# A change to a kernel

A Trainium2 kernel in raw Bass. Each change is traced through the code before it is run; then its result is given, and at the end why.

## The inputs

From the reference program:

~~~python
kernel_name = 'mk_xattn_ffn_d1_seqx_r4_1a51a3'
~~~

The reference program's inputs, by name, type and shape:

~~~text
x: float32 [4, 512, 512]
ctx_2048: float32 [4, 512, 512]
L0_xattn_Wh: float32 [4, 128, 128]
L0_xattn_wg_w: float32 [512, 512]
L0_xattn_wo_w: float32 [512, 512]
L0_xattn_gn_gamma: float32 [512]
L0_xattn_gn_beta: float32 [512]
L0_ffn_Wg: float32 [16, 512]
L0_ffn_W1: float32 [16, 352, 512]
L0_ffn_W3: float32 [16, 352, 512]
L0_ffn_W2: float32 [16, 512, 352]
L0_ffn_Ws1: float32 [704, 512]
L0_ffn_Ws3: float32 [704, 512]
L0_ffn_Ws2: float32 [512, 704]
~~~

## The kernel

This version passes the check below. Parts that the changes do not touch are left out, as marked.

~~~python
from contextlib import ExitStack
import concourse.bass as bass
from concourse import mybir
ALU = mybir.AluOpType
ACT = mybir.ActivationFunctionType
F32 = mybir.dt.float32
F32R = mybir.dt.float32r
BF16 = mybir.dt.bfloat16
I32 = mybir.dt.int32
U32 = mybir.dt.uint32
AX = mybir.AxisListType.X
P = 128
B, S, D = 4, 512, 512
H, HD = 4, 128
KT = D // P
ST = S // P
Q = 32
NQ = P // Q
TOK = B * S
NT = TOK // P
E, G, TOPG, TOPK = 16, 4, 2, 4
EG = E // G
INTER = 352
IC = 3
N_SHARED = 2
XR = 4
XG = 4
# ... lines 28 to 31 left out
WCOL = W13 + IC * D
NR = TOK * TOPK // P + E
# ... lines 34 to 48 left out
def pipeline(eng, tiles, parts, ramp=2, ring=2, each_pass=None):
    most = max(a for a, _ in parts)
    least = min(a for a, _ in parts)
    lo = min(max(0, ramp - least), tiles)
    hi = max(lo, tiles - max(0, most))
    hi -= (hi - lo) % ring
    def peeled(s):
        for ahead, fn in parts:
            t = s + ahead
            if 0 <= t < tiles:
                fn(t, t % ring, t // ring)
    for s in range(-max(0, most), lo):
        peeled(s)
    if hi > lo:
        with eng.Fori(0, (hi - lo) // ring) as j:
            if each_pass:
                each_pass(j)
            for u in range(ring):
                for ahead, fn in parts:
                    t = lo + u + ahead
# ... lines 69 to 85 stand in the diff
        while at < lo:
            peeled(at)
            at += 1
        if hi > lo:
            with eng.Fori(0, (hi - lo) // ring) as j:
# ... lines 91 to 100 stand in the diff
        at += 1
def xattn_moe(nc, x, heads, wg, wo, gn, wr, wexp, tables, qdecay, out):
    outer = ExitStack()
    with outer:
        def psum(name, shape, dt):
            return outer.enter_context(nc.psum_tensor(name, shape, dt))
        def sem(name):
            return outer.enter_context(nc.semaphore(name))
        def keep(name, shape, dt):
            return outer.enter_context(nc.sbuf_tensor(name, shape, dt))
# ... lines 111 to 115 left out
        with ExitStack() as parts:
            q_hi = parts.enter_context(nc.sbuf_tensor("q_hi", [P, B, S], F32R))
            q_lo = parts.enter_context(nc.sbuf_tensor("q_lo", [P, B, S], F32R))
            parts.enter_context(nc.sbuf_tensor("raw_keep", [P, WCOL - 2 * B * S + KT * D], F32))
# ... lines 120 to 127 left out
        with ExitStack() as early:
            def sb1(name, shape, dt):
                return early.enter_context(nc.sbuf_tensor(name, shape, dt))
# ... lines 131 to 143 left out
        with ExitStack() as routing:
            routing.enter_context(nc.sbuf_tensor("whi_first", [P, WCOL], F32))
            def sb4(name, shape, dt):
                return routing.enter_context(nc.sbuf_tensor(name, shape, dt))
# ... lines 148 to 157 left out
        with ExitStack() as late:
            late.enter_context(nc.sbuf_tensor("heads_keep", [P, KT * D + B * S + 2 * HCOL + AT_COL + HD + H * S + B + 2 * D], F32))
# ... lines 160 to 167 left out
        with ExitStack() as mid:
            def sb2(name, shape, dt):
                return mid.enter_context(nc.sbuf_tensor(name, shape, dt))
# ... lines 171 to 190 left out
        def sb3(name, shape, dt):
            return keep(name, shape, dt)
        xg = sb3("xg", [P, XG, D], F32)
        xhi = sb3("xhi", [P, 2, KT * P], F32R)
        xlo = sb3("xlo", [P, 2, KT * P], F32R)
        top8 = sb3("top8", [P, NT, 8], F32)
        top8f = sb3("top8f", [P, NT, 8], F32)
# ... lines 198 to 205 stand in the diff
        sloti = sb3("sloti", [P, NT * TOPK], I32)
        tabf = sb3("tabf", [1, NRP + E + 1 + NL], F32)
        order = sb3("order", [1, NRP + E + 1 + NL], I32)
        packf = sb3("packf", [1, NR // XG], F32)
        packed = sb3("packed", [1, NR // XG], I32)
# ... lines 211 to 216 stand in the diff
        ps = psum("ps", [P, 8, 512], F32)
        gate_d = nc.dram_tensor("gate_d", [TOK, D], F32, kind="Internal").ap()
# ... lines 219 to 224 stand in the diff
        x_loaded = [sem(f"x_loaded{r}") for r in range(XR)]
        cbf_ready, zero_ready, zeroed, y_zeroed = sem("cbf_ready"), sem("zero_ready"), sem("zeroed"), sem("y_zeroed")
        s1_stats, s1_aggr, s1_std, s1_rstd, s1_xn = (sem(f"s1_{n}") for n in ("stats", "aggr", "std", "rstd", "xn"))
        s1_tr = sem("s1_tr")
# ... lines 229 to 248 left out
        b_tr, b_xT, r_mm, r_ready = (sem(n) for n in ("b_tr", "b_xT", "r_mm", "r_ready"))
        xn_stored = [sem(f"xn_stored{r}") for r in range(XR)]
        rt, rt_low, rt_exp, rt_sel, rt_mm, rt_slots, rt_done = (sem(n) for n in ("rt", "rt_low", "rt_exp", "rt_sel", "rt_mm", "rt_slots", "rt_done"))
        raw_loaded = [sem(f"raw_loaded{p}") for p in range(2)]
        first_hi, first_lo, w_hi = (sem(n) for n in ("first_hi", "first_lo", "w_hi"))
        w13_ready, w2_ready = sem("w13_ready"), sem("w2_ready")
        xg_loaded = [sem(f"xg_loaded{r}") for r in range(XG)]
        x_tr = sem("x_tr")
# ... lines 257 to 262 stand in the diff
        scat_loaded = [sem(f"scat_loaded{r}") for r in range(XR)]
        scattered = [sem(f"scattered{r}") for r in range(XR)]
        gathered = [sem(f"gathered{r}") for r in range(GR)]
        comb = sem("comb")
# ... lines 267 to 272 left out
        def hold(eng, sem, value):
            if type(value) is not int:
                value = eng.snap(eng.to_reg(value))
            eng.wait_ge(c_loaded, 16)
            eng.wait_ge(sem, value)
# ... lines 278 to 280 left out
        def _(sp):
# ... lines 282 to 299 left out
            sp.dma_start(gn_sb[:, :, :], gn[None, :, :].to_broadcast([P, 2, D])).then_inc(w3_loaded, 16)
            sp.dma_start(wr_sb[:, :, :], wr.rearrange("(k p) n -> p k n", p=P)).then_inc(w3_loaded, 16)
            sp.wait_ge(zero_ready, 1)
            for c in range(NR // 8):
                sp.dma_start(xslot_d[c * 8 * P:(c + 1) * 8 * P, :].rearrange("(p r) n -> p r n", p=P),
                             zero[:, None, :].to_broadcast([P, 8, D])).then_inc(zeroed, 16)
            for c in range(NT * TOPK // 8, NR // 8):
                sp.dma_start(yslot_d[c * 8 * P:(c + 1) * 8 * P, :].rearrange("(p r) n -> p r n", p=P),
                             zero[:, None, :].to_broadcast([P, 8, D])).then_inc(y_zeroed, 16)
# ... lines 309 to 318 left out
            def store_xn(t, r, turn):
                sp.wait_ge(xn_ready, t + 1)
                sp.dma_start(rows(xn_d, t), xr[:, r, :]).then_inc(xn_stored[r], 16)
            def load_tile(base, src):
                def fn(t, r, turn):
                    sp.wait_ge(x_tr, base + t + 1)
                    blocks = rows(src, t).rearrange("(c i) (q n) -> i q c n", i=Q, q=NQ)
                    for q in range(NQ):
                        sp.dma_start(xg[q * Q:(q + 1) * Q, r, :].rearrange("i (c n) -> i c n", c=NQ),
                                     blocks[:, q, :, :]).then_inc(xg_loaded[r], 16)
                return fn
            def first_tiles(t, p, half):
                if 8 <= t < 8 + XG:
                    sp.wait_ge(gated, XG)
# ... lines 333 to 341 left out
            def store_y(t, r, turn):
                p = r % 2
                sp.wait_ge(y_out, 2 + NT + t + 1)
                sp.dma_start(rows(yslot_d, t), ysb[:, p, :]).then_inc(y_stored[p], 16)
            def store_out(t, r, turn):
                sp.wait_ge(y_out, 2 + NT + NR + t + 1)
                sp.wait_ge(comb, TOPK * (t + 1))
                sp.dma_start(rows(out, r * ST + turn), x1[:, t, :]).then_inc(out_stored[r % 2], 16)
            def load_scat(t, r, turn):
                if type(t) is not int or t >= XR:
                    sp.wait_ge(scattered[r], 16 * TOPK * turn)
                sp.dma_start(scat[:, r, :], rows(xn_d, t)).then_inc(scat_loaded[r], 16)
            pipeline(sp, NT, [(XG, next_tile), (3, load_scat)], ring=XG)
            sp.wait_ge(zeroed, 16 * (NR // 8))
            sp.wait_ge(rt_done, 1)
            def load_slots(t, r, turn):
                if type(t) is int and t < NL:
                    landed = sp.value_load(order[0:1, NRP + E + 1 + t:NRP + E + 2 + t], min_val=16 * TOPK, max_val=16 * TOPK * (NT // XR))
                    for i in range(XR):
                        hold(sp, scattered[i], landed)
                elif type(t) is int and t == NL:
# ... lines 363 to 371 stand in the diff
        def _(pool):
            def load_head(h):
                pool.wait_ge(s_mm, ST * (h - 1))
# ... lines 375 to 391 left out
            def at_remainder(h, j):
                blk = slice(AT_OFF[j], AT_OFF[j] + S - P * j)
                pool.wait_ge(at_high, ST * h + j + 1)
                pool.tensor_tensor(at_lo[:, blk], at_sb[:, blk], at_hi[:, blk].bitcast(F32), ALU.subtract).then_inc(at_rest, 1)
            def ctx_remainder(h):
                for b in range(B):
                    cols = slice(b * S, (b + 1) * S)
                    pool.wait_ge(c_high, B * h + b + 1)
                    pool.tensor_tensor(ctx_lo[:, cols], head_in[:, h % 2, cols], ctx_hi[:, cols].bitcast(F32), ALU.subtract).then_inc(c_rest, 1)
            def q_remainder(h):
                for b in range(B):
                    pool.wait_ge(q_high, B * h + b + 1)
                    pool.tensor_tensor(q_lo[:, b, :], q_sb[:, b, :], q_hi[:, b, :].bitcast(F32), ALU.subtract).then_inc(q_rest, 1)
            def first_gates():
# ... lines 406 to 408 left out
                pool.tensor_tensor(gate_gamma, gin[:, 0, :], gn_sb[:, 0, :], ALU.mult).then_inc(gate_affine, 1)
                pool.tensor_tensor(gate_beta, gin[:, 0, :], gn_sb[:, 1, :], ALU.mult).then_inc(gate_affine, 1)
                pool.sem_inc(o_gamma, 1)
                pool.sem_inc(o_beta, 1)
            def wo_remainder(h):
                pool.wait_ge(wo_high, h + 1)
                pool.tensor_tensor(wo_lo[:, h, :], wo_sb[:, h, :], wo_hi[:, h, :].bitcast(F32), ALU.subtract).then_inc(wo_low, 1)
# ... lines 416 to 432 left out
            pool.dma_start(raw[:, 0, :], wexp[0, :, :]).then_inc(raw_loaded[0], 16)
            def split(o, p, half, before):
                up, down = slice(0, W13), slice(W13, WCOL)
                hold(pool, raw_loaded[p], 16 * (half + 1))
                hold(pool, mm1, 2 + before)
                pool.tensor_copy(whi[:, p, up], raw[:, p, up]).then_inc(w_hi, 1)
                hold(pool, w_hi, 2 * o - 3)
                pool.tensor_tensor(wlo[:, p, up], raw[:, p, up], whi[:, p, up].bitcast(F32), ALU.subtract).then_inc(w13_ready, 1)
                hold(pool, mm2, before)
                pool.tensor_copy(whi[:, p, down], raw[:, p, down]).then_inc(w_hi, 1)
                hold(pool, w_hi, 2 * o - 2)
                pool.tensor_tensor(wlo[:, p, down], raw[:, p, down], whi[:, p, down].bitcast(F32), ALU.subtract).then_inc(w2_ready, 1)
            def next_raw(o, p):
                hold(pool, w13_ready, o + 1)
                hold(pool, w2_ready, o + 1)
                pool.dma_start(raw[:, p, :], wexp[bass.ds(o + 2, 1), :, :].rearrange("a p n -> p (a n)")).then_inc(raw_loaded[p], 16)
            def affine(t, p, half):
                hold(pool, o_normed, t + 1)
                pool.tensor_tensor(o_sb[:, bass.ds(t, 1), :], o_sb[:, bass.ds(t, 1), :], gn_sb[:, 0:1, :], ALU.mult).then_inc(o_gamma, 1)
                hold(pool, o_gamma, t + 1)
                pool.tensor_tensor(o_sb[:, bass.ds(t, 1), :], o_sb[:, bass.ds(t, 1), :], gn_sb[:, 1:2, :], ALU.add).then_inc(o_beta, 1)
            def first_low(t):
                pool.wait_ge(first_hi, t + 1)
                at = slice(t * PIECE, (t + 1) * PIECE)
                pool.tensor_tensor(wlo[:, 0, at], raw[:, 0, at], whi[:, 0, at].bitcast(F32), ALU.subtract).then_inc(first_lo, 1)
                if t == W13 // PIECE:
                    pool.wait_ge(first_lo, t + 1)
                    pool.sem_inc(w13_ready, 1)
            for t in range(1, NT):
                if t == B:
                    pool.wait_ge(wo_low, KT)
                    pool.wait_ge(o_mm, ST * H)
                    pool.dma_start(raw[:, 1, :], wexp[1, :, :]).then_inc(raw_loaded[1], 16)
# ... lines 466 to 470 left out
            pool.wait_ge(first_lo, NT)
            pool.sem_inc(w2_ready, 1)
            pool.wait_ge(gated, NT)
# ... lines 474 to 479 stand in the diff
            pool.wait_ge(zeroed, 16 * (NR // 8))
            for t in range(NT):
                if t == XR:
                    pool.wait_ge(rt_slots, 2)
                pool.wait_ge(mm1, 2 + (min(t + 2, NT) if t else 1))
# ... lines 485 to 493 left out
            pool.wait_ge(rt_done, 1)
            def tiles_through(o):
                return pool.value_load(order[0:1, bass.ds(o + NRP - 2, 1)], min_val=NT, max_val=NT + NR)
            def set_and_next(o, p, half):
                split(o + 2, p, half + 1, tiles_through(o + 2))
                if type(o) is int and o == 0:
                    pool.wait_ge(first_lo, 2 * NT)
                    pool.dma_start(raw[:, 1, :], wexp[3, :, :]).then_inc(raw_loaded[1], 16)
# ... lines 502 to 509 left out
            for t in range(NT):
                if 1 <= t < GR:
                    pool.wait_ge(gathered[t - 1], 16 * TOPK)
                if t >= GR:
                    pool.wait_ge(mm1, 2 + NT + NR + t - 2)
                    pool.wait_ge(comb, TOPK * (t - GR + 1))
# ... lines 516 to 520 left out
        def _(act):
            act.sem_inc(s1_gate, 2)
            act.sem_inc(y_out, 2)
# ... lines 524 to 526 left out
            def wg_split(ks):
                for k in ks:
                    act.wait_ge(w1_loaded[k], 16)
                    act.activation(wg_hi[:, k, :], wg_sb[:, k, :], ACT.Copy).then_inc(wg_high, 1)
# ... lines 531 to 538 left out
            def evac_1(t, p, half):
                act.wait_ge(s1_tr, XR + t + 1)
                act.wait_ge(s1_mm, t + 1)
                act.activation(xn_hi[:, p, :, :], ps[:, p, :], ACT.Copy).then_inc(s1_xT, 1)
# ... lines 543 to 571 left out
            def head(h, p, half):
# ... lines 573 to 578 left out
                for j in range(ST):
# ... lines 580 to 583 left out
                    if j == 1:
                        act.wait_ge(sum_mm, h + 1)
                        act.wait_ge(o_ready, ST * h)
                        act.activation(v_sum, ps[:, 6, :], ACT.Copy).then_inc(sum_ready, 1)
# ... lines 588 to 623 left out
            def first_high(slot):
                def fn(t, p, half):
                    if slot and type(t) is int and t == 0:
                        act.wait_ge(raw_loaded[1], 16)
                    act.activation(whi[:, slot, bass.ds(t * PIECE, PIECE)], raw[:, slot, bass.ds(t * PIECE, PIECE)], ACT.Copy).then_inc(first_hi, 1)
                return fn
            def evac_a(t, p, half):
# ... lines 631 to 633 left out
                act.activation(xT[:, p, :, :], ps[:, p, :], ACT.Copy).then_inc(a_xT, 1)
            std_o(0)
            act.sem_inc(o_normed, 1)
# ... lines 637 to 644 left out
            def evac_b(t, p, half):
                act.wait_ge(b_tr, t + 1)
                if type(t) is not int or t >= 2:
                    act.wait_ge(r_mm, t - 1)
                act.activation(xT2[:, p, :, :], ps[:, 4 + p, :], ACT.Copy).then_inc(b_xT, 1)
            def std_3(t, p, half):
                act.wait_ge(l_aggr, t + 1)
# ... lines 652 to 657 stand in the diff
                return fn
            def x_high(base):
                def fn(t, p, half):
                    act.wait_ge(x_tr, XG + base + t + 1)
                    act.wait_ge(mm1, base + t + 1)
                    act.activation(xhi[:, p, :], ps[:, p, :], ACT.Copy).then_inc(x_hi, 1)
                return fn
            def keep_tile(t, p):
                act.wait_ge(r_mm, t + 1)
                act.activation(logits[:, bass.ds(t, 1), :], ps[:, 6 + p:7 + p, 0:E], ACT.Copy).then_inc(r_ready, 1)
# ... lines 668 to 676 left out
            pipeline(act, NT, [(1, evac_on), (4, norm_ahead), (0, std_late), (0, std_3), (-2, evac_b_on), (0, first_high(0)), (-3, keep_logits), (0, early)])
            act.activation(sg[:, 0:1], const[:, C_EPS:C_EPS + 1], ACT.Silu).then_inc(warm, 1)
# ... lines 679 to 681 left out
            x_high(0)(1, 1, 0)
            keep_tile(NT - 2, 0)
            keep_tile(NT - 1, 1)
            act.wait_ge(warm, 2)
# ... lines 686 to 697 stand in the diff
            def x_high_on(t, p, half):
                if type(t) is not int or t >= 2:
                    x_high(0)(t, p, half)
            def silu_on(t, p, half):
                if type(t) is not int or t >= 1:
                    silu_g(0)(t, p, half)
            def second_high(t, p, half):
# ... lines 705 to 707 left out
                    if 0 <= i < NT:
                        first_high(1)(i, p, half)
            def exponents(t, p, half):
                if type(t) is int and t == 5:
# ... lines 712 to 720 stand in the diff
            pe.sem_inc(s1_mm, 2)
            pe.sem_inc(mm1, 2)
            pe.wait_ge(zero_ready, 1)
            for i in range(3):
                pe.matmul(ps[:, 7, :], zero[:, 0:P], zero[:, :], start=True, stop=True)
            pe.wait_ge(c_loaded, 16)
            def transposes(dst, src, n, done):
                for k in range(n):
                    mm = pe.transpose(dst[:, k * P:(k + 1) * P], src[:, k * P:(k + 1) * P], ident)
                mm.then_inc(done, 1)
# ... lines 731 to 870 left out
            def router(t, r, turn):
# ... lines 872 to 875 left out
                elif t == 0:
                    pe.wait_ge(o_ready, ST * H)
                for k in range(KT):
                    mm = pe.matmul(ps[:, 6 + p, 0:E], xT2[:, p, k, :], wr_sb[:, k, :], start=(k == 0), stop=(k == KT - 1))
                mm.then_inc(r_mm, 1)
# ... lines 881 to 897 stand in the diff
                            c = (2 * k + m) * INTER
                            xh, xl = xhi[:, p, k * P:(k + 1) * P], xlo[:, p, k * P:(k + 1) * P]
                            wh, wl = whi[:, a, c:c + INTER], wlo[:, a, c:c + INTER]
                            pe.matmul(ps[:, 2 + m, 0:INTER], xh, wh, start=(k == 0), stop=False)
                            pe.matmul(ps[:, 2 + m, 0:INTER], xh, wl, start=False, stop=False)
                            mm = pe.matmul(ps[:, 2 + m, 0:INTER], xl, wh, start=False, stop=(k == KT - 1))
                    if 1 in halves:
                        mm.then_inc(mm1, 1)
                return fn
            def first(t, place):
# ... lines 908 to 930 left out
            def down(base, which):
                def fn(t, r, turn):
                    p = r % 2
# ... lines 934 to 947 stand in the diff
                        mm = pe.matmul(ps[:, 5 + p, :], hl, wh, start=False, stop=(k == IC - 1))
                    mm.then_inc(mm2, 1)
                return fn
            def tr_h(base):
                def fn(t, p, half):
                    if base == 0 and type(t) is int and t == 0:
# ... lines 954 to 960 stand in the diff
                words[:] = [pe.value_load(packed[0:1, bass.ds(j + i, 1)], min_val=0, max_val=32 ** XG - 1) for i in range(2)]
            def routed(t, entry):
                if type(t) is int:
                    need = pe.value_load(order[0:1, t:t + 1], min_val=2, max_val=E + 1)
                else:
                    need = words[entry // XG] // 32 ** (entry % XG) % 32
                return bass.ds((need + 1) % 2, 1), need
            def last(t, place):
                return 1, NW
            def up_on(t, r, turn):
                if type(t) is int and t == 1:
                    up(0, first, (1,))(t, r, turn)
# ... lines 973 to 983 stand in the diff
                p = r % 2
                hold(dve, x_loaded[r], 16 * (turn + 1))
                dve.bn_stats(st1[:, p, :], xq[:, r, :]).then_inc(s1_stats, 1)
                hold(dve, s1_stats, t + 1)
                dve.bn_aggr(mv1[:, p, :], st1[:, p, :]).then_inc(s1_aggr, 1)
            def norm_1(t, r, turn):
# ... lines 990 to 993 left out
                dve.tensor_scalar(xq[:, r, :], xq[:, r, :], mv1[:, p, 0:1], sd1[:, p, 1:2], ALU.subtract, ALU.mult).then_inc(s1_xn, 1)
            def low_1(t, r, turn):
# ... lines 996 to 999 left out
                dve.tensor_tensor(xn_lo[:, p, :, :], ps[:, p, :].rearrange("p (k n) -> p k n", k=KT),
                                  xn_hi[:, p, :, :].bitcast(F32), ALU.subtract).then_inc(s1_xlo, 1)
            def wg_rest(k):
                dve.wait_ge(wg_high, k + 1)
                dve.tensor_tensor(wg_lo[:, k, :], wg_sb[:, k, :], wg_hi[:, k, :].bitcast(F32), ALU.subtract).then_inc(wg_low, 1)
# ... lines 1005 to 1021 left out
            dve.sem_inc(x_tr, XG)
# ... lines 1023 to 1027 left out
            def queries(h):
                dve.wait_ge(s_mm, ST * h)
                for b in range(B):
                    dve.wait_ge(q_mm, B * h + b + 1)
                    dve.tensor_tensor(q_sb[:, b:b + 1, :], ps[:, q_bank(h, b):q_bank(h, b) + 1, :], qdec[:, h:h + 1, :], ALU.mult).then_inc(q_ready, 1)
# ... lines 1033 to 1036 left out
            def scores(h):
                for j in range(ST):
                    dve.wait_ge(s_abs, ST * h + j + 1)
                    blk = at_sb[:, AT_OFF[j]:AT_OFF[j] + S - P * j]
                    dve.tensor_scalar(blk, blk, 1.0, 0.0, ALU.subtract, ALU.max).then_inc(at_max, 1)
# ... lines 1042 to 1105 left out
            last = H - 1
# ... lines 1107 to 1131 left out
            def second_low(t):
                dve.wait_ge(first_hi, NT + t + 1)
                at = slice(t * PIECE, (t + 1) * PIECE)
                dve.tensor_tensor(wlo[:, 1, at], raw[:, 1, at], whi[:, 1, at].bitcast(F32), ALU.subtract).then_inc(first_lo, 1)
# ... lines 1136 to 1144 left out
            def norm_x2(t, r, turn):
# ... lines 1146 to 1149 left out
                if type(t) is not int or t >= 2:
                    dve.wait_ge(b_tr, t - 1)
                if type(t) is not int or t >= XR:
                    dve.wait_ge(xn_stored[r], 16 * turn)
                dve.tensor_scalar(xr[:, r:r + 1, :], x1[:, bass.ds(t, 1), :], mv1[:, p, 0:1], sd1[:, p, 1:2],
                                  ALU.subtract, ALU.mult).then_inc(xn_ready, 1)
# ... lines 1156 to 1160 left out
            def h_mult(base):
                def fn(t, p, half):
                    dve.wait_ge(silu, base + t + 1)
                    dve.wait_ge(h_tr, base + t)
                    dve.tensor_tensor(hx[:, 0:INTER], ps[:, 3, 0:INTER], sg[:, :], ALU.mult).then_inc(h_ready, 1)
                return fn
            def x_turn(base):
                def fn(t, r, turn):
                    p = r % 2
                    dve.wait_ge(xg_loaded[r], 16 * NQ * (base // XG + turn + 1))
                    if base or type(t) is not int or t >= 2:
                        dve.wait_ge(x_lo, base + t - 1)
                    dve.transpose(ps[:, p, :], xg[:, r, :].rearrange("p (c k j) -> p k c j", c=NQ, k=KT)).then_inc(x_tr, 1)
                return fn
            def x_low(base):
                def fn(t, r, turn):
                    p = r % 2
                    dve.wait_ge(x_hi, base + t + 1)
# ... lines 1179 to 1188 stand in the diff
                dve.wait_ge(mm2, base + t + 1)
                dve.tensor_tensor(x1[:, bass.ds(t, 1), :], x1[:, bass.ds(t, 1), :], ps[:, 5 + p:6 + p, :], ALU.add).then_inc(y_out, 1)
              return fn
            mine = gsc[:, :, :, None].to_broadcast([P, NT, G, G])
# ... lines 1193 to 1210 left out
            def r_groups(q):
# ... lines 1212 to 1214 left out
                for t in range(PART * q, PART * (q + 1)):
                    last = dve.max(top8[:, t, :], masked[:, t, :])
                step(last)
            def r_indices(q):
                for t in range(PART * q, PART * (q + 1)):
                    last = dve.max_index(top8i[:, t, :], top8[:, t, :], masked[:, t, :])
# ... lines 1221 to 1249 left out
            def r_shifted():
                first = top8[:, :, 0:1]
                step(dve.tensor_tensor(score[:, :, :], logits[:, :, :], first.to_broadcast([P, NT, E]), ALU.subtract))
                dve.tensor_tensor(top8f[:, :, 0:TOPK], top8[:, :, 0:TOPK], first.to_broadcast([P, NT, TOPK]), ALU.subtract).then_inc(rt_low, 1)
# ... lines 1254 to 1272 left out
            def r_packed():
# ... lines 1274 to 1279 left out
                dve.tensor_copy(packed[:, :], packf[:, :]).then_inc(rt_done, 1)
# ... lines 1281 to 1296 left out
                    r_shifted()
                if t == 6:
                    r_weights()
            def x_turn_r(t, r, turn):
# ... lines 1301 to 1313 stand in the diff
                        second_low(i)
                if type(t) is int and t == NT - 3:
                    dve.wait_ge(first_lo, 2 * NT)
                    dve.sem_inc(w13_ready, 1)
                    dve.sem_inc(w2_ready, 1)
            def x_turn_on(t, r, turn):
                if type(t) is not int or t >= XG:
                    x_turn(0)(t, r, turn)
# ... lines 1322 to 1330 left out
            def between(t, r, turn):
# ... lines 1332 to 1342 left out
                if s == 16:
                    x_turn(0)(1, 1, 0)
                    r_experts(0)
                    x_low(0)(1, 1, 0)
            pipeline(dve, NT, [(2, gate_ahead), (1, low_on), (0, stats_late), (0, norm_x1), (-1, norm_x2), (-3, between)], ramp=NT, ring=XR)
            r_beaten(1)
            r_groups(1)
            dve.wait_ge(h_pad, 1)
            h_mult(0)(0, 0, 0)
            r_indices(1)
# ... lines 1353 to 1366 stand in the diff
                    for n in range(begin, end):
                        t, k = n // TOPK, n % TOPK
                        if k == 0:
                            dve.wait_ge(gathered[t % GR], 16 * TOPK * (t // GR + 1))
                        dve.wait_ge(y_out, issued["y_out"])
                        if n:
                            dve.wait_ge(comb, n)
                        dve.scalar_tensor_tensor(x1[:, t:t + 1, :], gath[:, t % GR, k:k + 1, :], top8[:, t:t + 1, k],
                                                 x1[:, t:t + 1, :], ALU.mult, ALU.add).then_inc(comb, 1)
                        issued["comb"] += 1
# ... lines 1377 to 1385 stand in the diff
    r = np.arange(P)
    c[:, C_ID:C_ID + P] = np.eye(P)
    c[:, C_UP:C_UP + P] = r[:, None] < r[None, :]
    c[:, C_ONE:C_ONE + P] = 1.0
    e = np.arange(E)
    c[:, C_IOTA:C_IOTA + E] = e
    c[:, C_CAP:C_CAP + E] = P * e
    c[:, C_LT:C_LT + E * E] = (e[None, :] < e[:, None]).reshape(-1)
# ... lines 1394 to 1401 left out
    c[:, C_KDEC:C_KDEC + H * ST] = key.reshape(H * ST, P).T
    return c, query.astype(np.float32)
def kernel(**inputs):
    import numpy as np
    import concourse.bacc as bacc
    from concourse.bass_utils import run_bass_kernel_spmd as run
    x = np.ascontiguousarray(inputs["x"]).reshape(TOK, D)
    ctxT = np.ascontiguousarray(inputs["ctx_2048"]).reshape(TOK, D).T.reshape(H, HD, TOK)
# ... lines 1410 to 1428 stand in the diff
              "tables_in": tables, "qdecay_in": qdecay}
    arrays = {n: np.ascontiguousarray(a) for n, a in arrays.items()}
    nc = bacc.Bacc("TRN2", target_bir_lowering=False, num_devices=1)
    aps = [nc.dram_tensor(n, a.shape, mybir.dt.from_np(a.dtype), kind="ExternalInput").ap() for n, a in arrays.items()]
    out = nc.dram_tensor("y_out", (B, S, D), F32, kind="ExternalOutput").ap()
    xattn_moe(nc, *aps, out.rearrange("b s d -> (b s) d"))
    r = run(nc, [arrays], core_ids=[0])
    return r.results[0]["y_out"]
~~~

## The check

Each version is built for the chip and then run in the instruction-level simulator with its race detector on. The run must end, and the outputs must be finite and agree with the reference within bounds. A version can fail by a data race, a semaphore race, a deadlock, NaN or inf, wrong values, a read of memory that it has not written, or a refusal by the build. The simulator fills memory that was never written with NaN and refuses most reads of bytes that still belong to an earlier tile.

## Change 1, to the kernel above

~~~diff
--- before.py
+++ after.py
@@ -69,17 +69,19 @@
                     fn(ring * j + t, t % ring, j + t // ring)
     for s in range(hi, tiles - min(0, least)):
         peeled(s)
-def stream(eng, phases, aheads, ring, ramp=2):
+def stream(eng, phases, ring, ramp=2):
+    aheads = [a for ph in phases for a, fn in ph[2]]
     most, least = max(aheads), min(aheads)
     starts = [sum(ph[0] for ph in phases[:i]) for i in range(len(phases) + 1)]
     def peeled(s):
-        for i, ahead in enumerate(aheads):
-            for p, (tiles, looped, fns, each_pass) in enumerate(phases):
+        for i in range(len(phases[0][2])):
+            for p, (tiles, looped, parts, each_pass) in enumerate(phases):
+                ahead, fn = parts[i]
                 t = s + ahead - starts[p]
-                if 0 <= t < tiles and fns[i]:
-                    fns[i](t, t % ring, t // ring)
+                if 0 <= t < tiles and fn:
+                    fn(t, t % ring, t // ring)
     at = -max(0, most)
-    for p, (tiles, looped, fns, each_pass) in enumerate(phases):
+    for p, (tiles, looped, parts, each_pass) in enumerate(phases):
         lo = starts[p] + min(max(0, ramp - least), tiles)
         hi = max(lo, starts[p] + tiles - max(0, most))
         hi = hi - (hi - lo) % ring if looped else lo
@@ -91,10 +93,10 @@
                 if each_pass:
                     each_pass(j)
                 for u in range(ring):
-                    for i, ahead in enumerate(aheads):
+                    for ahead, fn in parts:
                         t = lo - starts[p] + u + ahead
-                        if fns[i]:
-                            fns[i](ring * j + t, t % ring, j + t // ring)
+                        if fn:
+                            fn(ring * j + t, t % ring, j + t // ring)
             at = hi
     while at < starts[-1] - min(0, least):
         peeled(at)
@@ -198,8 +200,8 @@
         score = sb3("score", [P, NT, E], F32)
         total = sb3("total", [P, 2, NT], F32)
         hx = sb3("hx", [P, IC * P], F32)
-        hhi = sb3("hhi", [P, IC * P], F32R)
-        hlo = sb3("hlo", [P, IC * P], F32R)
+        hhi = [sb3("hhi", [P, IC * P], F32R)]
+        hlo = [sb3("hlo", [P, IC * P], F32R)]
         sg = sb3("sg", [P, INTER], F32)
         ntile = sb3("ntile", [P, 2, E], F32)
         slotf = sb3("slotf", [P, NT * TOPK], F32)
@@ -211,6 +213,10 @@
         ecmp = sb3("ecmp", [1, NR, E], F32)
         ysb = sb3("ysb", [P, 2, D], F32)
         scat = sb3("scat", [P, XR, D], F32)
+        hhi.append(sb3("hhi_odd", [P, IC * P], F32R))
+        hlo.append(sb3("hlo_odd", [P, IC * P], F32R))
+        hrow = sb3("hrow", [P, 2, IC * P], F32)
+        hblk = sb3("hblk", [P, XG, IC * P], F32)
         wo_sb = raw[:, 1, 0:KT * D].rearrange("p (k n) -> p k n", k=KT)
         gate_gamma, gate_beta = head_in[:, 0, 2 * S:3 * S], head_in[:, 0, 3 * S:4 * S]
         gath = raw[:, :, :].rearrange("p a n -> p (a n)")[:, 0:GR * TOPK * D].rearrange("p (r k n) -> p r k n", r=GR, k=TOPK)
@@ -219,6 +225,7 @@
         xn_d = nc.dram_tensor("xn_d", [TOK, D], F32, kind="Internal").ap()
         xslot_d = nc.dram_tensor("xslot_d", [NR * P, D], F32, kind="Internal").ap()
         yslot_d = nc.dram_tensor("yslot_d", [NR * P, D], F32, kind="Internal").ap()
+        h_d = nc.dram_tensor("h_d", [XG * P, IC * P], F32, kind="Internal").ap()
         qdec_loaded = sem("qdec_loaded")
         c_loaded, t_loaded, w3_loaded = sem("c_loaded"), sem("t_loaded"), sem("w3_loaded")
         w1_loaded = [sem(f"w1_loaded{c}") for c in range(KT)]
@@ -257,6 +264,8 @@
         x_hi, x_lo = sem("x_hi"), sem("x_lo")
         mm1 = sem("mm1")
         silu, h_ready, h_tr, h_hi, h_lo, h_pad = (sem(n) for n in ("silu", "h_ready", "h_tr", "h_hi", "h_lo", "h_pad"))
+        h_stored = [sem(f"h_stored{r}") for r in range(XG)]
+        h_loaded = [sem(f"h_loaded{r}") for r in range(XG)]
         mm2 = sem("mm2")
         y_out = sem("y_out")
         y_stored = [sem(f"y_stored{p}") for p in range(2)]
@@ -363,9 +372,26 @@
                     for i in range(XR):
                         sp.wait_ge(scattered[i], 16 * TOPK * (NT // XR))
                 load_tile(NT, xslot_d)(t, r, turn)
+            def store_h(t, r, turn):
+                if type(t) is int and t == NR - 1:
+                    return
+                hold(sp, h_ready, NT + t + 1)
+                if type(t) is not int or t >= XG:
+                    hold(sp, h_loaded[r], 16 * NQ * turn)
+                sp.dma_start(h_d[r * P:(r + 1) * P, :], hrow[:, r % 2, :]).then_inc(h_stored[r], 16)
+            def load_h(t, r, turn):
+                if type(t) is int and t == NR - 1:
+                    return
+                hold(sp, h_stored[r], 16 * (turn + 1))
+                if type(t) is not int or t >= XG:
+                    hold(sp, h_tr, NT + t - XG + 1)
+                blocks = h_d[r * P:(r + 1) * P, :].rearrange("(c i) (q n) -> i q c n", i=Q, q=NQ)
+                for q in range(NQ):
+                    sp.dma_start(hblk[q * Q:(q + 1) * Q, r, :].rearrange("i (c n) -> i c n", c=NQ),
+                                 blocks[:, q, :, :]).then_inc(h_loaded[r], 16)
             sp.wait_ge(y_zeroed, 16 * (NR - NT * TOPK) // 8)
-            stream(sp, [(NR, True, (load_slots, store_y, None), None),
-                        (NT, False, (load_tile(NT + NR, xn_d), None, store_out), None)], (XG, -1, -3), XG)
+            stream(sp, [(NR, True, [(0, store_h), (XG + 2, load_slots), (-3, store_y), (0, load_h)], None),
+                        (NT, False, [(0, None), (XG + 2, load_tile(NT + NR, xn_d)), (-4, store_out), (0, None)], None)], XG)
             for p in range(2):
                 sp.wait_ge(out_stored[p], 16 * (NT // 2))
         @block.gpsimd
@@ -474,6 +500,9 @@
             pool.memset(hx[:, :], 0.0).then_inc(h_pad, 1)
             for r in range(XR):
                 pool.wait_ge(xn_stored[r], 16 * (NT // XR))
+            pool.wait_ge(b_tr, NT)
+            pool.wait_ge(r_mm, NT)
+            pool.memset(hrow[:, :, :], 0.0).then_inc(h_pad, 1)
             pool.wait_ge(first_lo, NT)
             pool.dma_start(raw[:, 0, :], wexp[2, :, :]).then_inc(raw_loaded[0], 16)
             pool.wait_ge(rt_slots, 1)
@@ -652,6 +681,10 @@
                 act.activation(sd1[:, p, 0:1], mv1[:, p, 1:2], ACT.Sqrt, bias=const[:, C_EPS:C_EPS + 1]).then_inc(l_std, 1)
             def silu_g(base):
                 def fn(t, p, half):
+                    if base == NT and type(t) is int and t == NR - 1:
+                        act.wait_ge(silu, base + t)
+                        act.sem_inc(silu, 1)
+                        return
                     act.wait_ge(mm1, 2 + base + t + 1)
                     act.wait_ge(h_ready, base + t)
                     act.activation(sg[:, :], ps[:, 2, 0:INTER], ACT.Silu).then_inc(silu, 1)
@@ -686,12 +719,22 @@
             silu_g(0)(0, 0, 0)
             def h_high(base):
                 def fn(t, p, half):
+                    if base == NT and type(t) is int and t == NR - 1:
+                        return
                     act.wait_ge(h_tr, base + t + 1)
-                    act.wait_ge(mm2, base + t)
-                    act.activation(hhi[:, :], ps[:, 4, 0:IC * P], ACT.Copy).then_inc(h_hi, 1)
+                    if base or type(t) is not int or t >= 2:
+                        act.wait_ge(mm2, base + t - 1)
+                    act.activation(hhi[p][:, :], ps[:, 4, 0:IC * P], ACT.Copy).then_inc(h_hi, 1)
+                    if base == NT and type(t) is int and t == NR - 2:
+                        act.wait_ge(h_hi, base + t + 1)
+                        act.sem_inc(h_hi, 1)
                 return fn
             def y_evac(t, p, half):
                 act.wait_ge(mm2, NT + t + 1)
+                if type(t) is int and t == NR - 1:
+                    act.wait_ge(y_out, 2 + NT + t)
+                    act.sem_inc(y_out, 1)
+                    return
                 if type(t) is not int or t >= 2:
                     act.wait_ge(y_stored[p], 16 * half)
                 act.activation(ysb[:, p, :], ps[:, 5 + p, :], ACT.Copy).then_inc(y_out, 1)
@@ -712,9 +755,15 @@
                     act.wait_ge(rt_low, 1)
                     act.activation(score[:, :, :], score[:, :, :], ACT.Exp).then_inc(rt_exp, 1)
                     act.activation(top8f[:, :, 0:TOPK], top8f[:, :, 0:TOPK], ACT.Exp).then_inc(rt_exp, 1)
-            pipeline(act, NT, [(1, x_high_on), (0, silu_on), (0, h_high(0)), (0, second_high), (0, exponents)], ramp=12)
-            stream(act, [(NR, True, (x_high(NT), silu_g(NT), y_evac, h_high(NT)), None),
-                         (NT, True, (x_high(NT + NR), silu_g(NT + NR), None, h_high(NT + NR)), None)], (1, 0, -1, 0), 2)
+            def expert_high(t, p, half):
+                if type(t) is int and t >= NT - 2:
+                    x_high(NT)(t - NT + 2, p, 0)
+            def x_high_e(t, p, half):
+                if type(t) is not int or t >= 2:
+                    x_high(NT)(t, p, half)
+            pipeline(act, NT, [(1, x_high_on), (0, silu_on), (0, h_high(0)), (0, second_high), (0, exponents), (0, expert_high)], ramp=12)
+            stream(act, [(NR, True, [(0, silu_g(NT)), (-2, h_high(NT)), (2, x_high_e), (-3, y_evac)], None),
+                         (NT, True, [(0, silu_g(NT + NR)), (-1, h_high(NT + NR)), (2, x_high(NT + NR)), (0, None)], None)], 2)
         @block.tensor
         def _(pe):
             pe.sem_inc(s1_tr, XR)
@@ -881,17 +930,21 @@
             def up(base, which, halves=(0, 1)):
                 def fn(t, r, turn):
                     p = r % 2
-                    a, need = which(t, 2 + r)
+                    a, need = which(t, XG + (r + 2) % XG)
+                    two = base == NT and type(t) is int and t in (2, 3)
                     pe.wait_ge(x_lo, base + t + 1)
-                    if 1 in halves:
+                    if 1 in halves and not two:
                         pe.wait_ge(h_ready, base + t)
                     else:
                         pe.wait_ge(silu, base + t)
                     if base == NT and type(t) is int and t == NR - 1:
+                        pe.wait_ge(mm1, 2 + base + t)
                         pe.sem_inc(mm1, 1)
                         return
                     pe.wait_ge(w13_ready, need)
                     for m in halves:
+                        if two and m:
+                            pe.wait_ge(h_ready, base + t)
                         if base == 0 and type(t) is int and t == 0:
                             pe.wait_ge(x1_ready, NT - 1 + m)
                         for k in range(KT):
@@ -934,14 +987,14 @@
                     a, need = which(t, (r + 2) % XG)
                     pe.wait_ge(h_lo, base + t + 1)
                     if base == NT and type(t) is int and t == NR - 1:
-                        pe.wait_ge(y_out, base + t + 1)
+                        pe.wait_ge(mm2, base + t)
                         pe.sem_inc(mm2, 1)
                         return
                     pe.wait_ge(w2_ready, need)
                     pe.wait_ge(y_out, base + t + 1)
                     for k in range(IC):
                         c = W13 + k * D
-                        hh, hl = hhi[:, k * P:(k + 1) * P], hlo[:, k * P:(k + 1) * P]
+                        hh, hl = hhi[p][:, k * P:(k + 1) * P], hlo[p][:, k * P:(k + 1) * P]
                         wh, wl = whi[:, a, c:c + D], wlo[:, a, c:c + D]
                         pe.matmul(ps[:, 5 + p, :], hh, wh, start=(k == 0), stop=False)
                         pe.matmul(ps[:, 5 + p, :], hh, wl, start=False, stop=False)
@@ -954,7 +1007,7 @@
                         pe.wait_ge(h_pad, 1)
                     pe.wait_ge(h_ready, base + t + 1)
                     pe.wait_ge(h_lo, base + t)
-                    transposes(ps[:, 4, :], hx[:, :], IC, h_tr)
+                    transposes(ps[:, 4, :], hrow[:, p % 2, :] if base else hx[:, :], IC, h_tr)
                 return fn
             words = []
             def load_words(j):
@@ -973,11 +1026,18 @@
                     route()
                 elif type(t) is not int or t:
                     up(0, first)(t, r, turn)
+            def down_on(t, r, turn):
+                if type(t) is int and t == NT - 1:
+                    pe.wait_ge(rt_done, 1)
+                    up(NT, routed)(0, 0, 0)
+                down(0, first)(t, r, turn)
+            def up_e(t, r, turn):
+                if type(t) is not int or t:
+                    up(NT, routed)(t, r, turn)
             up(0, first, (0,))(1, 1, 0)
-            pipeline(pe, NT, [(-1, down(0, first)), (0, tr_h(0)), (1, up_on)], ring=XG, ramp=3)
-            pe.wait_ge(rt_done, 1)
-            stream(pe, [(NR, True, (down(NT, routed), tr_h(NT), up(NT, routed)), load_words),
-                        (NT, True, (down(NT + NR, last), tr_h(NT + NR), up(NT + NR, last)), None)], (-1, 0, 1), XG)
+            pipeline(pe, NT, [(-1, down_on), (0, tr_h(0)), (1, up_on)], ring=XG, ramp=3)
+            stream(pe, [(NR, True, [(0, None), (-2, down(NT, routed)), (2, up_e)], load_words),
+                        (NT, True, [(0, tr_h(NT + NR)), (-1, down(NT + NR, last)), (2, up(NT + NR, last))], None)], XG)
         @block.vector
         def _(dve):
             def stats_1(t, r, turn):
@@ -1179,10 +1239,41 @@
                     dve.tensor_tensor(xlo[:, p, :], ps[:, p, :], xhi[:, p, :].bitcast(F32), ALU.subtract).then_inc(x_lo, 1)
                 return fn
             def h_low(base):
-                def fn(t, p, half):
+                def fn(t, r, turn):
+                    p = r % 2
+                    if base == NT and type(t) is int and t == NR - 1:
+                        return
                     dve.wait_ge(h_hi, base + t + 1)
-                    dve.tensor_tensor(hlo[:, :], ps[:, 4, 0:IC * P], hhi[:, :].bitcast(F32), ALU.subtract).then_inc(h_lo, 1)
+                    dve.tensor_tensor(hlo[p][:, :], ps[:, 4, 0:IC * P], hhi[p][:, :].bitcast(F32), ALU.subtract).then_inc(h_lo, 1)
+                    if base == NT and type(t) is int and t == NR - 2:
+                        dve.wait_ge(h_lo, base + t + 1)
+                        dve.sem_inc(h_tr, 1)
+                        dve.sem_inc(h_lo, 1)
                 return fn
+            def h_row(base):
+                def fn(t, r, turn):
+                    if base == NT and type(t) is int and t == NR - 1:
+                        dve.wait_ge(h_ready, base + t)
+                        dve.sem_inc(h_ready, 1)
+                        return
+                    dve.wait_ge(silu, base + t + 1)
+                    if base == NT:
+                        if type(t) is int and t == 0:
+                            dve.wait_ge(h_pad, 2)
+                        if type(t) is not int or t >= 2:
+                            dve.wait_ge(h_stored[(r + 2) % XG], 16 * (turn + r // 2))
+                    elif t < 2:
+                        dve.wait_ge(h_stored[2 - t], 16 * (NR // XG))
+                    else:
+                        dve.wait_ge(h_tr, base + t - 1)
+                    dve.tensor_tensor(hrow[:, r % 2, 0:INTER], ps[:, 3, 0:INTER], sg[:, :], ALU.mult).then_inc(h_ready, 1)
+                return fn
+            def h_turn(t, r, turn):
+                if type(t) is int and t == NR - 1:
+                    return
+                dve.wait_ge(h_loaded[r], 16 * NQ * (turn + 1))
+                dve.wait_ge(h_lo, NT + t)
+                dve.transpose(ps[:, 4, 0:IC * P], hblk[:, r, :].rearrange("p (c k j) -> p k c j", c=NQ, k=IC)).then_inc(h_tr, 1)
             def add_shared(base):
               def fn(t, r, turn):
                 p = r % 2
@@ -1301,13 +1392,12 @@
                 if type(t) is not int or t >= 2:
                     x_turn(NT)(t, r, turn)
             def x_low_r(t, r, turn):
-                if type(t) is not int or t >= 1:
+                if type(t) is not int or t >= 2:
                     x_low(NT)(t, r, turn)
             def expert_rows(t, r, turn):
-                if type(t) is int and t == NT - 1:
-                    x_turn(NT)(0, 0, 0)
-                    x_low(NT)(0, 0, 0)
-                    x_turn(NT)(1, 1, 0)
+                if type(t) is int and t >= NT - 2:
+                    x_turn(NT)(t - NT + 2, r - 2, 0)
+                    x_low(NT)(t - NT + 2, r - 2, 0)
             def second_set(t, r, turn):
                 for i in (2 * t - 8, 2 * t - 7) if type(t) is int else ():
                     if 0 <= i < NT:
@@ -1353,14 +1443,16 @@
             r_experts(1)
             h_low(0)(0, 0, 0)
             x_turn(0)(2, 2, 0)
-            issued = {"comb": 0, "y_out": 2 + NT + NR}
+            issued = {"comb": 0, "y_out": 2 + NT}
             def add_last(t, r, turn):
                 p = r % 2
                 dve.wait_ge(mm2, NT + NR + t + 1)
                 if issued["comb"]:
                     dve.wait_ge(comb, issued["comb"])
+                if t == 0:
+                    dve.wait_ge(y_out, 2 + NT + NR)
                 dve.tensor_tensor(x1[:, t:t + 1, :], x1[:, t:t + 1, :], ps[:, 5 + p:6 + p, :], ALU.add).then_inc(y_out, 1)
-                issued["y_out"] += 1
+                issued["y_out"] = 2 + NT + NR + t + 1
             def combine(quarter):
                 def fn(s, r, turn):
                     begin, end = (max(0, min(TOPK * NT, ((4 * u + v) - 4 * LAG) * PACE // 8)) for u, v in ((s, quarter), (s, quarter + 1)))
@@ -1377,9 +1469,10 @@
                 return fn
             pipeline(dve, NT, [(2, x_turn_on), (1, x_low_on), (0, h_mult_on), (0, route_1), (0, route_2), (-1, add_shared(0)), (0, h_low_on),
                                (0, second_set), (0, expert_rows)], ramp=11, ring=XG)
-            stream(dve, [(NR, True, (x_turn_r, None, x_low_r, None, h_mult(NT), None, None, h_low(NT), None), None),
-                         (NT, False, (x_turn(NT + NR), combine(0), x_low(NT + NR), combine(1), h_mult(NT + NR), add_last, combine(2),
-                                      h_low(NT + NR), combine(3)), None)], (2, 0, 1, 0, 0, -1, 0, 0, 0), XG)
+            stream(dve, [(NR, True, [(0, h_row(NT)), (-2, h_turn), (0, None), (2, x_turn_r), (-2, h_low(NT)), (0, None), (2, x_low_r),
+                                     (0, None), (0, None), (0, None)], None),
+                         (NT, False, [(0, h_row(NT + NR)), (0, None), (0, combine(0)), (2, x_turn(NT + NR)), (-1, h_low(NT + NR)), (0, combine(1)),
+                                      (2, x_low(NT + NR)), (-2, add_last), (0, combine(2)), (0, combine(3))], None)], XG)
 def constants():
     import numpy as np
     c = np.zeros((P, C_ALL), np.float32)
@@ -1410,19 +1503,21 @@
     wh = np.ascontiguousarray(inputs["L0_xattn_Wh"])
     heads = np.concatenate([ctxT, wh, wh.transpose(0, 2, 1)], axis=2)
     gn = np.stack([inputs["L0_xattn_gn_gamma"], inputs["L0_xattn_gn_beta"]])
-    def pieces(w1, w3, w2):
+    def pieces(w1, w3, w2, turned):
         def blocked(w):
             return w.T.reshape(NQ, KT, Q, INTER).transpose(1, 0, 2, 3).reshape(KT, P, INTER)
         up = np.stack([blocked(w1), blocked(w3)], axis=2)
         down = np.zeros((IC * P, D), w2.dtype)
         down[:INTER] = w2.T
+        if turned:
+            down = down.reshape(NQ, IC, Q, D).transpose(1, 0, 2, 3).reshape(IC * P, D)
         return np.concatenate([up.transpose(1, 0, 2, 3).reshape(P, W13),
                                down.reshape(IC, P, D).transpose(1, 0, 2).reshape(P, IC * D)], axis=1)
     w1, w3, w2 = (np.asarray(inputs[f"L0_ffn_W{n}"]) for n in (1, 3, 2))
     s1, s3, s2 = (np.asarray(inputs[f"L0_ffn_Ws{n}"]) for n in (1, 3, 2))
-    shared = [pieces(s1[i * INTER:(i + 1) * INTER], s3[i * INTER:(i + 1) * INTER], s2[:, i * INTER:(i + 1) * INTER])
+    shared = [pieces(s1[i * INTER:(i + 1) * INTER], s3[i * INTER:(i + 1) * INTER], s2[:, i * INTER:(i + 1) * INTER], False)
               for i in range(N_SHARED)]
-    wexp = np.stack([shared[0]] + [pieces(w1[e], w3[e], w2[e]) for e in range(E)] + [shared[1]])
+    wexp = np.stack([shared[0]] + [pieces(w1[e], w3[e], w2[e], True) for e in range(E)] + [shared[1]])
     tables, qdecay = constants()
     arrays = {"x_in": x, "heads_in": heads, "wg_in": inputs["L0_xattn_wg_w"], "wo_in": inputs["L0_xattn_wo_w"],
               "gn_in": gn, "router_in": np.asarray(inputs["L0_ffn_Wg"]).T, "wexp_in": wexp,
~~~

### Trace

1. Hunks, in order.
 - `stream` carries (ahead, fn) pairs per phase.
 - `hhi`/`hlo` become lists of two. `hrow`, `hblk`, DRAM `h_d` and semaphores `h_stored[4]`, `h_loaded[4]` are new.
 - SP gains `store_h` and `load_h`; its aheads become 0, 6, -3, 0 and -4.
 - Pool zeroes `hrow`.
 - ACT changes `silu_g`, `h_high`, `y_evac` and adds `expert_high` and `x_high_e`.
 - PE changes `up`, `down`, `tr_h`, adds `down_on` and `up_e`, and drops expert `tr_h`.
 - DVE adds `h_row` and `h_turn`, and changes `h_low`, `expert_rows`, `add_last` and its stream.
 - The host permutes the rows of W2 for routed experts.

2. Constants: NT=16, XG=4, NR=64+16=80. PE stream: least -2 gives lo=4; most 2 gives hi=78, trimmed to 76. Loop `up` tiles are 6+4j..9+4j with entries 4..7, so `packed[j+1]` digits 0..3. Loop `down` tiles are 2+4j..5+4j with entries 0..3 of `packed[j]`. Both mean that `packed[m]` digit d is tile 2+4m+d. The old pair (down 0..3, up 2+r) gives the same table. j ends at 17, so index 18 is under 20.

3. Other bounds. SP: lo=6, hi=74, 17 trips. ACT: lo=5, hi=77, and `h_high` at t=3+u has parity equal to its p. Phase 1 begins at s=84 on SP, when the phase 0 `store_y` (-3) is finished. `load_slots` is peeled through t=11, where it was 8, so its integer branches still occur.

4. Does the round trip permute h correctly? `load_h` puts token c*32+i, feature q*96+n, at `hblk[q*32+i, r, c*96+n]`. The DVE 32x32 transpose, with n=k*32+j, yields partition q*32+j, column k*128+c*32+i. The weight row for chunk k, partition q*32+j must be feature q*96+k*32+j. `reshape(NQ, IC, Q, D).transpose(1, 0, 2, 3)` gives exactly that. Shared pieces pass `False` and still use PE `tr_h`. Columns 352..383 are zeroed once in both `hrow` halves; `h_row` writes 0:INTER only, after `h_pad` 2.

5. Can `hrow` be overwritten under its store? Tile 2 waits `h_stored[0]` 16 (tile 0); tile 4 waits `h_stored[2]` 16 (tile 2); tile 6 waits `h_stored[0]` 32 (tile 4). Shared tile 0 waits `h_stored[2]` 320, the twentieth store, tile 78, half 0. Shared tile 1 waits `h_stored[1]` 320, tile 77, half 1. Tile 2 then waits `h_tr` 97, the PE read of shared tile 0. All exact.

6. DRAM and `hblk`: `store_h(t)` waits `h_loaded[r]` 64*turn, `load_h` waits `h_stored[r]` 16*(turn+1) and `h_tr` for tile t-4. The Trainium skill's DMA page says that only the full completion count orders one DMA after another; every wait takes the full count, and no later DMA on the slot is issued before it.

7. PSUM bank 4: `h_turn(t)` waits `h_lo` NT+t, so both readers of tile t-1 are done. The first one waits for 16, after all PE transposes. PE's first return waits `h_lo` 96, incremented after `h_tr` reaches 96. `h_high` waits `mm2` base+t-1, which covers `down(t-2)` on `hhi[p]`; `hlo[p]` inherits it through `h_hi`.

8. Dummy tile 79. `silu`: own wait 95, then 96. `h_ready`: 95, then 96. `h_hi` is topped up after tile 78 to 96; `h_tr` and `h_lo` likewise. `mm1` goes 97 to 98 and `mm2` 95 to 96. `y_evac` waits `y_out` 97 and makes it 98. `store_y(79)` stores old `ysb[1]`, written by tile 77, into slot 79, which no token reaches since at most 79 tiles hold data. `add_last(0)` waits 98 before DVE increments `y_out`, so the two incrementers stay ordered. `combine` before it waits 18, the shared sums, which is the x1 dependency.

9. Cycle in steady state? At step s: DVE does `h_row(s)`, `h_turn(s-2)`, `x_turn(s+2)`, `h_low(s-2)`, `x_low(s+2)`; ACT `silu(s)`, `h_high(s-2)`, `x_high(s+2)`, `y_evac(s-3)`; PE `down(s-2)`, `up(s+2)`. `up(s+2)` needs `h_row(s+1)`, which needs `silu(s+1)` and `up(s+1)`, both earlier. SP at s blocks on `x_turn(s+2)`, which needs `load_h(s-2)`, already issued. No cycle.

10. Start of experts. DVE steps 14 and 15 do `x_turn`/`x_low` for tiles 0 and 1 with r-2 = 0, 1. ACT `expert_high` is in a pipeline with lo=12, hi=14, so t=14 and 15 are integers. `x_high(NT)(0)` needs `mm1` 17, from `up(14)`. Scatters need at most `mm1` 18, from `up(15)`, which needs `x_low(15)` and `h_mult(14)`, both earlier on DVE. `up(NT)(0)` precedes `down(15)` and needs weight set 2, ready from DVE at step 13. Tiles 2 and 3 wait `silu` before bank 2 and `h_ready` before bank 3, matching the readers.

11. Weight supply: `up(T)` now follows only `down(T-4)`. Pool's split of set e comes after set e-1's lower half, which holds `mm2` through set e-3. If e-1 and e-2 had one tile each, that needs `down(T-3)`, behind `up(T)`: a hang. The mean is 512 rows, about four tiles per expert, so two adjacent experts of at most two tiles together would be needed. The inputs do not print that; it is improbable.

12. The tail: `store_y(79)` is at SP s=82 behind `load_tile` 8, which needs DVE `x_turn` of shared tile 4, after `combine(0)` at s=2. If `LAG` were 2 or less, `combine` would already wait on a gather there. `LAG` and `PACE` are left out. Later tail waits loosen: before loading tile 15, SP needs `comb` for tile 4 where it formerly needed tile 7.

13. Memory. `hrow` is zeroed after `xn_stored`, `b_tr` and `r_mm`, so its likely former owners are done. `hhi_odd` is first written by ACT after `keep_tile` saw `r_mm` 16. `hblk` is first written after `h_ready` 17. Growth is 12288 bytes; the total cannot be formed from the printed lines. The new `dve.transpose` operand has the form and dtype of the existing one.

14. The riskiest new access is `h_row` reusing `hrow`, closed by `h_stored[(r + 2) % XG]`. Remaining doubt is the hidden `LAG`, the hidden space total and one-tile experts. The forecast is that the version passes.

Verdict before the run: it passes the check (chance of passing: 72 in 100).

### Result

The version passed the check. It also gave the right result on a Trainium2 chip.

## Why change 1 passed

A near version failed with a semaphore race:

~~~text
SemaphoreRace: DVE (I-8814) increments semaphore 229:y_out from 98 to 99 and is not ordered after PE (I-7015)'s wait for it >= 98, which can be met by Activation (I-3261) (incremented it to 98) and also by this update: on hardware the wait may pass after either.
~~~

From that version to this one:

~~~diff
--- before.py
+++ after.py
@@ -1450,4 +1450,6 @@
                 if issued["comb"]:
                     dve.wait_ge(comb, issued["comb"])
+                if t == 0:
+                    dve.wait_ge(y_out, 2 + NT + NR)
                 dve.tensor_tensor(x1[:, t:t + 1, :], x1[:, t:t + 1, :], ps[:, 5 + p:6 + p, :], ALU.add).then_inc(y_out, 1)
                 issued["y_out"] = 2 + NT + NR + t + 1
~~~

The easiest place to break was the hand-over of `y_out` from ACT to DVE. It starts at 2, the shared adds bring it to 18, and expert `y_evac` brings it to 97. The dummy tile's `act.sem_inc(y_out, 1)` then makes 98. In `down(NT + NR, last)`, PE waits for `base + t + 1`, which is 98 for shared tile 1.

Without the added wait, DVE's `add_last(0)` needs `mm2` 97, the shared tile 0 product, and the `comb` count issued before it. Nothing there follows ACT's last increment, because `combine` now starts from `issued = {"comb": 0, "y_out": 2 + NT}`, a wait of 18. The near version lacked the extra wait. Its message names exactly this pair: DVE's increment to 99 could stand in for ACT's increment to 98 at PE's wait.

The lines `if t == 0:` and `dve.wait_ge(y_out, 2 + NT + NR)` put DVE's first `y_out` increment of that phase after ACT's last one. `t` is always an integer there, since that phase is not looped, and later `add_last` calls follow on the same queue. The rule comes from the message and the repair together: an increment that could also meet a wait must be ordered after that wait or after the increment meant for it.

The data hand-overs hold separately: after a store, `hrow` is reused only after the full `h_stored` count (from shared tile 2 on, where nothing was stored, after `h_tr`), and the DMA page of the Trainium skill says that only the full count means the data has landed.

The trace in hindsight. The forecast was right. Step 8 decided it: it counted `y_out` to 98 and found that `add_last(0)` waits for 98 before DVE increments, the order the near version lacked. One detail is false. Step 3: "Phase 1 begins at s=84 on SP". With ahead 6, its first load comes at s=74; s=84 is only where `store_out` reaches tile 0. The check's result settles three doubts for the checked inputs: the space total of step 13, the one-tile experts of step 11, and the hang feared in step 12. Steps 11 and 12 rested on left-out lines (the meaning of `tiles_through`, `LAG`, `PACE`). Step 11's hang stays not run for other routings.

To carry over. When a change lowers a wait that also separated two engines incrementing one semaphore, check that the second engine's increments are still ordered after the first one's last increment, a dummy tile's bare `sem_inc` included, or after the waits that they could also meet.
